# A change to a kernel

A Trainium2 kernel in raw Bass. Each change is traced through the code before it is run; then its result is given, and at the end why.

## The inputs

The reference program's inputs, by name, type and shape:

~~~text
x: float32 [6250, 96]
src: int32 [106250]
dst: int32 [106250]
edge_attr_17: float32 [106250, 17]
edge_attr_96: float32 [106250, 96]
L0_gnn_W1: float32 [96, 17]
L0_gnn_b1: float32 [96]
L0_gnn_W2: float32 [96, 96]
L0_gnn_b2: float32 [96]
L0_gnn_Ws: float32 [96, 96]
L0_gnn_bs: float32 [96]
L0_gnn_Wn: float32 [96, 96]
L0_gnn_bn: float32 [96]
L1_gnn_W_self1: float32 [96, 96]
L1_gnn_W_neigh1: float32 [96, 96]
L1_gnn_b1: float32 [96]
L1_gnn_W_self2: float32 [96, 96]
L1_gnn_W_neigh2: float32 [96, 96]
L1_gnn_b2: float32 [96]
L2_gnn_Wq: float32 [96, 96]
L2_gnn_bq: float32 [96]
L2_gnn_Wk: float32 [96, 96]
L2_gnn_bk: float32 [96]
L2_gnn_We: float32 [96, 96]
L2_gnn_be: float32 [96]
L2_gnn_Wv: float32 [96, 96]
L2_gnn_bv: float32 [96]
L3_gnn_Wl1: float32 [96, 96]
L3_gnn_bl1: float32 [96]
L3_gnn_Wr1: float32 [96, 96]
L3_gnn_Wl2: float32 [96, 96]
L3_gnn_bl2: float32 [96]
L3_gnn_Wr2: float32 [96, 96]
~~~

## The kernel

This version passes the check below. Parts that the changes do not touch are left out, as marked.

~~~python
import concourse.bass as bass
from concourse import mybir
from contextlib import ExitStack
F32 = mybir.dt.float32
BF16 = mybir.dt.bfloat16
I32 = mybir.dt.int32
ALU = mybir.AluOpType
ACT = mybir.ActivationFunctionType
AX = mybir.AxisListType
P = 128
D = 96
ATTR = 17
HEADS = 8
HD = D // HEADS
N = 6250
E = 106250
TILES = -(-N // P)
NP = TILES * P
T = 4
GE = T * P
SLOTS = 4
BODIES = -(-E // (GE * SLOTS))
GROUPS = BODIES * SLOTS
EP = GROUPS * GE
WIN = 64
WIDE = 448
WIDES = NP // WIDE
TILE_LAG = 5
AHEAD = 2
HIGH = D + HEADS
EPS = 1e-5
BLOCK = 16
BLOCKS = P // BLOCK
BT = 3
CODES = BLOCK * TILES
RING = 4
CHUNKS = 4
PIECES = BLOCKS
PIECE_K = [TILES * g // PIECES for g in range(PIECES + 1)]
PARTS = 3
CREDIT = 4
GATED, SAGE, ATTEND = "gated", "sage", "attend"
ROUNDS = [(GATED, "first"), (SAGE, "hidden"), (SAGE, "project"), (ATTEND, "attended"),
          (SAGE, "hidden"), (SAGE, "output")]
LAYER_SRC = {"first": "x", "hidden": "x", "project": "h", "output": "h"}
NORMED = [r for r, (_, n) in enumerate(ROUNDS) if n != "hidden"]
BLENDED = [r for r, (_, n) in enumerate(ROUNDS) if n in ("hidden", "project", "output")]
SUMMED = [2, 5]
HIDDEN = [r for r, (_, n) in enumerate(ROUNDS) if n == "hidden"]
WEIGHTED = [r for r, (k, _) in enumerate(ROUNDS) if k != SAGE]
BUILD = 1
LOADING = [2, 4, 5]
BEFORE = {1: 0, 2: 1, 4: 3, 5: 4}
CODE_STEPS = 5
SERVED = {0: 1, 1: 2, 3: 4, 4: 5}
RUNS = {
    True: dict(edge=WEIGHTED, own=[0], kept=[0, 2, 3], stored=[5], turned=[0, 1, 2, 3, 4]),
    False: dict(edge=list(range(6)), own=[r for r, (_, n) in enumerate(ROUNDS) if n != "attended"],
                kept=[0, 1, 2, 3, 4], stored=[0, 1, 3, 4, 5], turned=[2]),
}
W_NAMES = ["gate2", "self0", "bias0", "neigh0", "selfs1", "neigh1", "selfs2", "neigh2", "edge",
           "key", "value", "query", "selfs4", "neigh4", "selfs5", "neigh5"]
W_COL = {n: i * (D + 1) for i, n in enumerate(W_NAMES)}
W_WIDTH = len(W_NAMES) * (D + 1) + 1
ROUND_W = {1: ("selfs1", "neigh1"), 2: ("selfs2", "neigh2"), 4: ("selfs4", "neigh4"), 5: ("selfs5", "neigh5")}
C_IDENT, C_IOTA, C_WIDE, C_LIMIT = 0, P, P + WIDE, P + WIDE + WIDES
C_EPS = C_LIMIT + BODIES
C_NODE = C_EPS + 1
C_SHIFT = C_NODE + 1
C_CUM = C_SHIFT + TILES * BLOCKS
C_TRI = C_CUM + BLOCKS + 1
C_WIDTH = C_TRI + TILES
def build(nc, x, src, dst, dst_next, pairs, codes, dst_row, base, attr17, attr96, gate1, weights, consts, out):
    with ExitStack() as ctx:
        def sb(name, shape, dt=F32):
            return ctx.enter_context(nc.sbuf_tensor(name, shape, dt))
        def sem(name):
            return ctx.enter_context(nc.semaphore(name))
        table = {r: nc.dram_tensor(f"table{r}", (NP, D), F32).ap() for r in (0, 1, 3, 4)}
        table_kv = nc.dram_tensor("table_kv", (NP, 2 * D), F32).ap()
        table_q = nc.dram_tensor("table_q", (NP, D), F32).ap()
        table_qp = nc.dram_tensor("table_qp", (NP, PARTS * D), BF16).ap()
        matrix = nc.dram_tensor("matrix", (NP, NP), BF16).ap()
        block_starts = nc.dram_tensor("block_starts", (TILES, BLOCKS), I32).ap()
# ... lines 85 to 137 left out
        before = sb("before", [TILES, BLOCKS + 1])
# ... lines 139 to 169 left out
        bank = [ctx.enter_context(nc.psum_tensor(f"bank{i}", [P, 512], F32)) for i in range(8)]
        PRODUCT = [bank[4], bank[5]]
        TURN, NODE = bank[6], bank[7]
# ... lines 173 to 195 left out
        node_made = sem("node_made"); node_kept = sem("node_kept"); table_stored = sem("table_stored")
# ... lines 197 to 203 left out
        chunk_summed = sem("chunk_summed"); folded = sem("folded"); acc_cleared = sem("acc_cleared")
        served_summed = sem("served_summed"); served_kept = sem("served_kept"); y_part_made = sem("y_part_made")
        kv_stored = sem("kv_stored"); q_stored = sem("q_stored")
        ident = con[:, C_IDENT:C_IDENT + P]
        def w(name, k=D + 1, n=D):
            return wts[0:k, W_COL[name]:W_COL[name] + n]
        plan = {}
        def group(r, b, q, of=None, back=0):
            k = (of or plan["edge"]).index(r)
            return b * SLOTS + (k * GROUPS + q + 1 + CREDIT - back)
        def tile(r, j, of=None, back=0):
            k = r if of is None else of.index(r)
            return j + (k * TILES + 1 + CREDIT - back)
        def body(r, b, of=None, back=0):
            k = (of or plan["edge"]).index(r)
            return b + (k * BODIES + 1 - back)
        def block_of(j, g):
            return j * BLOCKS + (g + 1 + CREDIT)
        def hot_of(j, g, i, back=0):
            return j * (BLOCKS * BT) + (g * BT + i + 1 + CREDIT - back)
        def chunk_of(r, j, c=CHUNKS - 1):
            return j * CHUNKS + (BLENDED.index(r) * TILES * CHUNKS + c + 1)
        def loads_of(r, p, half):
            return half * 16 + (LOADING.index(r) * ((TILES + 1 - p) // 2) + 1) * 16
        def y_step(r, j, n):
            return j * 4 + (list(SERVED).index(r) * TILES * 4 + CREDIT + 1 + n)
        def q_part(j, step):
            return j * 5 + (CREDIT + 1 + step)
        def window(r, b, q, v, back=0):
            return b * (SLOTS * WIDES) + v + ((r * GROUPS + q) * WIDES + 1 + CREDIT - back)
        def start(eng, *sems):
            for s in sems:
                eng.sem_inc(s, CREDIT)
        def passed(eng):
            eng.sem_inc(waits_passed[eng.engine], 1)
        def schedule(eng, r, near, groups, nodes):
            if near:
                with eng.Fori(0, TILE_LAG) as b:
                    groups(b, lambda place: None)
                with eng.Fori(TILE_LAG, BODIES) as b:
                    groups(b, lambda place: nodes(place, b - TILE_LAG, b))
                for j in range(BODIES - TILE_LAG, TILES):
                    for place in range(SLOTS + 1):
                        nodes(place, j, BODIES)
            else:
                with eng.Fori(0, BODIES) as b:
                    groups(b, lambda place: None)
                with eng.Fori(0, TILES - 1) as j:
                    for place in range(SLOTS + 1):
                        nodes(place, j, BODIES)
                for place in range(SLOTS + 1):
                    nodes(place, TILES - 1, BODIES)
        def dense(eng, r, step):
            lag = 1 if r == BUILD else 0
            def at(s, parity, half):
                def j(back):
                    if isinstance(s, int) and not 0 <= s - back < TILES:
                        return None
                    n = s - back if isinstance(s, int) else half * 2 + (parity - back)
                    return n, (parity - back) % 2, half + (parity - back) // 2
                step(j, lag)
            for s in range(4):
                at(s, s % 2, s // 2)
            with eng.Fori(2, TILES // 2) as half:
                for parity in range(2):
                    at(half * 2 + parity, parity, half)
            for s in range(TILES - TILES % 2, TILES + lag + 2):
                at(s, s % 2, s // 2)
        def window_starts(eng, b):
            _, starts = nc.values_load_multi_w_load_instructions(
                base_int[0:1, bass.ds(b * SLOTS, SLOTS)], engines=[eng.engine], min_val=0, max_val=NP - WIN)
            return starts
        def either(eng, program):
            eng.wait_ge(ready, 1)
            near = eng.value_load(near_flag[0:1, 0:1], min_val=0, max_val=1)
            with eng.If(near):
                plan.update(RUNS[True])
                program(True)
            with eng.Else():
                plan.update(RUNS[False])
                program(False)
        block = ctx.enter_context(nc.Block())
        @block.sync
        def _(sp):
# ... lines 288 to 299 left out
            def find_starts():
                sp.wait_ge(starts_made, 3)
                sp.dma_start(block_starts, starts_int[:, :]).then_inc(starts_stored, 16)
                sp.wait_ge(starts_stored, 16)
                sp.dma_start(starts_row[:, :], block_starts.rearrange("(o j) b -> o (j b)", o=1)).then_inc(starts_landed, 16)
                sp.wait_ge(starts_landed, 16)
            def build(j, lag):
                if j(0):
                    n, p, half = j(0)
                    if not isinstance(n, int) or n >= 2:
                        sp.wait_ge(code_step, n * CODE_STEPS + (CREDIT - CODE_STEPS))
                    for g in range(0, BLOCKS, 4):
                        _, four = nc.values_load_multi_w_load_instructions(
                            starts_row[0:1, slice(n * BLOCKS + g, n * BLOCKS + g + 4) if isinstance(n, int) else bass.ds(n * BLOCKS + g, 4)],
                            engines=[sp.engine], min_val=0, max_val=2 * EP)
                        for i in range(4):
# ... lines 316 to 319 left out
            def store(n, p, half):
                sp.wait_ge(block_kept, block_of(n, BLOCKS - 1))
                rows_at = slice(n * P, (n + 1) * P) if isinstance(n, int) else bass.ds(n * P, P)
                sp.dma_start(matrix[rows_at, :], strip[p][:, 0:NP]).then_inc(strip_stored[p], 16)
            def load(r):
                def step(j, lag):
                    if not j(0):
                        return
                    n, p, half = j(0)
                    rows_at = slice(n * P, (n + 1) * P) if isinstance(n, int) else bass.ds(n * P, P)
                    for c in range(CHUNKS):
                        if isinstance(n, int) and n < 2:
                            sp.wait_ge(*last_use[r])
                        else:
                            sp.wait_ge(chunk_summed, chunk_of(r, n, c) - 2 * CHUNKS)
                        cols = slice(PIECE_K[2 * c] * P, PIECE_K[2 * c + 2] * P)
                        sp.dma_start(strip[p][:, cols], matrix[rows_at, cols]).then_inc(chunk_landed[p][c], 16)
                return step
            def program(near):
                for r, (kind, _) in enumerate(ROUNDS):
                    if kind == SAGE:
                        if near and r == BUILD:
                            find_starts()
                            dense(sp, r, build)
                            for p in range(2):
                                sp.wait_ge(strip_stored[p], 16 * ((TILES + 1 - p) // 2))
                        elif near:
                            dense(sp, r, load(r))
                        continue
                    if kind == ATTEND:
                        sp.wait_ge(q_stored, 16 * TILES + 16)
                    with sp.Fori(0, BODIES) as b:
                        starts = window_starts(sp, b) if kind == ATTEND and near else None
                        for q in per:
                            if kind == GATED:
                                sp.wait_ge(hidden_summed, group(r, b, q, [0], SLOTS))
                                sp.dma_start(attr_n[q][:, :], attr17[:, bass.ds((b * SLOTS + q) * GE, GE)]).then_inc(attr_landed[q], 16)
                            else:
                                sp.wait_ge(weights_summed, group(r, b, q, WEIGHTED, SLOTS))
                                sp.dma_start(attr_w[q][0:D, :], attr96[:, bass.ds((b * SLOTS + q) * GE, GE)]).then_inc(attr_landed[q], 16)
                                if near:
                                    sp.wait_ge(onehot_t_made, group(r, b, q, [r], SLOTS))
                                    sp.dma_start(dst_wide[q][:, :], dst_row[:, bass.ds((b * SLOTS + q) * GE, GE)].partition_broadcast(WIN)).then_inc(dst_wide_landed[q], 16)
                                    sp.wait_ge(query_summed, group(r, b, q, [r], SLOTS))
                                    sp.dma_start(q_win[q][:, :], table_qp[bass.ds(starts[q], WIN), :]).then_inc(q_win_landed[q], 16)
                sp.wait_ge(table_stored, 16 * TILES * len(plan["stored"]) + 16)
            either(sp, program)
        @block.gpsimd
        def _(pool):
            def program(near):
                for r in plan["edge"]:
                    kind = ROUNDS[r][0]
                    if kind == ATTEND and near:
                        pool.wait_ge(chunk_summed, chunk_of(r - 1, TILES - 1))
                        nc.gpsimd.memset(acc[:, :], 0.0).then_inc(acc_cleared, 1)
                    if kind == ATTEND:
                        pool.wait_ge(kv_stored, 16 * TILES + 16)
                        pool.wait_ge(q_stored, 16 * TILES + 16)
                    elif r:
                        pool.wait_ge(table_stored, 16 * TILES * (plan["stored"].index(r - 1) + 1) + 16)
                    width = 2 * D if kind == ATTEND else D
                    with pool.Fori(0, BODIES) as b:
                        for q in per:
                            pool.wait_ge(idx_staged, group(r, b, q))
                            passed(pool)
                            for t in range(T):
                                pool.indirect_dma_start(
                                    out=rows[q][:, t * width:(t + 1) * width], out_offset=None, in_=gathered_from[r],
                                    in_offset=bass.IndirectOffsetOnAxis(ap=staged[q][:, t:t + 1], axis=0),
                                ).then_inc(rows_landed[q], 16)
                            if kind == ATTEND and not near:
                                pool.wait_ge(products_made, group(r, b, q, [r], 1))
                                passed(pool)
                                for t in range(T):
                                    pool.indirect_dma_start(
                                        out=q_rows[:, t * D:(t + 1) * D], out_offset=None, in_=table_q,
                                        in_offset=bass.IndirectOffsetOnAxis(ap=staged_dst[q][:, t:t + 1], axis=0),
                                    ).then_inc(q_rows_landed, 16)
            either(pool, program)
        @block.scalar
        def _(act):
            start(act, idx_staged, exp_made, acc_staged, acc_zeroed, x_staged,
                  x_turn_made, root_made, node_kept, new_turn_made, kvq_made, block_kept, served_kept)
            for s in (table_stored, kv_stored, q_stored):
                act.sem_inc(s, 16)
            def at(j, size):
                return slice(j * size, (j + 1) * size) if isinstance(j, int) else bass.ds(j * size, size)
            def deviation(r, j):
                if r in NORMED:
                    act.wait_ge(moments_made, tile(r, j, NORMED))
                    act.wait_ge(node_made, tile(r, j, back=1))
                    nc.scalar.activation(root[:, :], moments[:, 1:2], ACT.Sqrt, bias=con[:, C_EPS:C_EPS + 1]).then_inc(root_made, 1)
            def keep(r, j, near):
                what = ROUNDS[r][1]
                act.wait_ge(node_made, tile(r, j))
                if r in plan["kept"]:
                    passed(act)
                    kept = hs_all if what == "hidden" else xs_all
                    nc.scalar.copy(kept[:, at(j, D)], new_tile[:, :]).then_inc(node_kept, 1)
                if r in plan["stored"]:
                    k = N - j * P if isinstance(j, int) and what == "output" and j == TILES - 1 else P
                    act.dma_start(stored_to[r][slice(j * P, j * P + k) if isinstance(j, int) else bass.ds(j * P, k), :],
                                  new_tile[0:k, :]).then_inc(table_stored, 16)
            def turn(r, j):
                act.wait_ge(new_turned, tile(r, j, plan["turned"]))
                nc.scalar.copy(new_turn[0:D, :], TURN[0:D, 0:P]).then_inc(new_turn_made, 1)
            def serve(r, j, near):
                if r in SERVED:
                    act.wait_ge(served_summed, tile(r, j, list(SERVED)))
                    act.wait_ge(y_part_made, y_step(r, j, -1))
                    passed(act)
                    nc.scalar.copy(own_all[:, at(j, D)], NODE[:, 0:D])
                    nc.scalar.copy(y_tile[:, :], NODE[:, D:2 * D]).then_inc(served_kept, 1)
                    return
                act.wait_ge(kvq_summed, tile(r, j, [r]))
                act.wait_ge(kv_stored, 16 * j + 16)
                act.wait_ge(q_stored, 16 * j + 16)
                nc.scalar.copy(kvq_tile[:, 0:2 * D], NODE[:, 0:2 * D])
                nc.scalar.mul(kvq_tile[:, 2 * D:3 * D], NODE[:, 2 * D:3 * D], float(HD) ** -0.5).then_inc(kvq_made, 1)
                act.wait_ge(kvq_made, tile(r, j, [r]))
                act.dma_start(table_kv[at(j, P), :], kvq_tile[:, 0:2 * D]).then_inc(kv_stored, 16)
                if not near:
                    act.dma_start(table_q[at(j, P), :], kvq_tile[:, 2 * D:3 * D]).then_inc(q_stored, 16)
            def store_q(j):
                act.wait_ge(q_part_made, q_part(j, 4))
                act.dma_start(table_qp[at(j, P), :], q_parts[:, :, :].rearrange("p k d -> p (k d)")).then_inc(q_stored, 16)
            def strips(r):
                def step(j, lag):
                    for g in range(BLOCKS):
                        done, ready_tile = j(lag + 1), j(lag + 2)
                        if g == 1 and ready_tile and r in plan["turned"]:
                            turn(r, ready_tile[0])
                        if g == 3 and done:
                            deviation(r, done[0])
                        if g == 4 and ready_tile and r in plan["turned"]:
                            serve(r, ready_tile[0], True)
                        if g == 6 and done:
                            keep(r, done[0], True)
                        if r == BUILD and j(0):
                            n, p, half = j(0)
                            if g == 0:
                                if not isinstance(n, int) or n >= 2:
                                    act.wait_ge(chunk_summed, chunk_of(r, n) - 2 * CHUNKS)
                                    act.wait_ge(strip_stored[p], half * 16)
                            act.wait_ge(hot_summed, hot_of(n, g, BT - 1))
                            to = strip[p].rearrange("p (k d) -> p k d", d=P)
                            for h in range(2):
                                ins = nc.scalar.copy(to[:, :, g * BLOCK + h * BLOCK // 2:g * BLOCK + (h + 1) * BLOCK // 2],
                                                     bank[2 * (g % 2) + h][:, 0:CODES // 2].rearrange("p (d k) -> p k d", k=TILES))
                            ins.then_inc(block_kept, 1)
                    if r == 2 and j(lag + 2):
                        store_q(j(lag + 2)[0])
                return step
            def groups(r, near):
                kind = ROUNDS[r][0]
                def run(b, node):
                    for q in per:
                        node(q)
                        n = q + AHEAD
                        act.wait_ge(group_summed, group(r, b, n, back=SLOTS))
                        passed(act)
                        cols = bass.ds((b * SLOTS + n) * T, T)
                        if not near:
                            nc.scalar.copy(staged_dst[n % SLOTS][:, :], dst_idx[:, cols])
                        nc.scalar.copy(staged[n % SLOTS][:, :], src_idx[:, cols]).then_inc(idx_staged, 1)
                        if kind == ATTEND:
                            act.wait_ge(capped_made, group(r, b, q, [r]))
                            act.wait_ge(group_summed, group(r, b, q, back=SLOTS))
                            nc.scalar.activation(msg[q][:, :, D:HIGH], capped[q % 2][:, :, :], ACT.Exp).then_inc(exp_made, 1)
                    node(SLOTS)
                return run
            def nodes(r, near):
                what = ROUNDS[r][1]
                operand = hs_all if LAYER_SRC.get(what) == "h" else xs_all
                def run(place, j, b):
                    cols = slice(j * P, (j + 1) * P) if isinstance(j, int) else bass.ds(j * P, P)
                    feats = slice(j * D, (j + 1) * D) if isinstance(j, int) else bass.ds(j * D, D)
                    if place == 0:
                        act.wait_ge(group_added, group(r, b, 0, back=1))
                        act.wait_ge(node_made, tile(r, j, back=1))
                        passed(act)
                        nc.scalar.copy(acc_tile[:, :], acc[:, cols]).then_inc(acc_staged, 1)
                        if r in plan["own"]:
                            nc.scalar.copy(x_tile[:, :], operand[:, feats]).then_inc(x_staged, 1)
                    if place == 1 and not near:
                        act.wait_ge(acc_staged, tile(r, j, plan["edge"]))
                        passed(act)
                        nc.scalar.copy(acc[:, cols], zeros[0:HIGH, :]).then_inc(acc_zeroed, 1)
                    if place == 1 and r in plan["own"]:
                        act.wait_ge(x_turned, tile(r, j, plan["own"]))
                        nc.scalar.copy(x_turn[0:D, :], TURN[0:D, 0:P]).then_inc(x_turn_made, 1)
                    if place == 3:
                        deviation(r, j)
                    if place == SLOTS:
                        keep(r, j, near)
                        if r in plan["turned"]:
                            turn(r, j)
                            serve(r, j, near)
                return run
            def program(near):
                for q in range(AHEAD):
                    if not near:
                        nc.scalar.copy(staged_dst[q][:, :], dst_idx[:, q * T:(q + 1) * T])
                    nc.scalar.copy(staged[q][:, :], src_idx[:, q * T:(q + 1) * T]).then_inc(idx_staged, 1)
                act.wait_ge(x_landed, 16)
                for r in range(len(ROUNDS)):
                    if r in plan["edge"]:
                        schedule(act, r, near, groups(r, near), nodes(r, near))
                    else:
                        dense(act, r, strips(r))
            either(act, program)
        @block.vector
        def _(dve):
            start(dve, hidden_made, onehot_t_made, q_part_made, onehot_made, msg_made, group_added, key_scaled, products_made, score_summed, score_low,
                  capped_made, wide_rel_made, wide_hot_made, wide_added, degree_made, averaged_made, blended, resid_made, stats_made,
                  moments_made, rstd_made, denom_made, inv_denom_made, attended, node_made,
                  code_step, hot_made, folded, y_part_made)
            nc.vector.memset(zeros[:, :], 0.0)
            nc.vector.memset(x_turn[D:D + 1, :], 1.0)
            nc.vector.memset(new_turn[D:D + 1, :], 1.0)
            for i in range(2):
                nc.vector.memset(hidden[i][D:D + 1, :], 1.0)
            for q in per:
                nc.vector.memset(attr_w[q][D:D + 1, :], 1.0)
                nc.vector.memset(msg[q][:, :, D:D + 1], 1.0)
            nc.vector.memset(worst[:, 6:7], 0.0).then_inc(cleared, 1)
            dve.wait_ge(cleared, 1)
            steps = [0]
            def then(ins):
                steps[0] += 1
                ins.then_inc(prep, 1)
                dve.wait_ge(prep, steps[0])
# ... lines 552 to 556 left out
            then(nc.vector.tensor_copy(dst_f[:, :], dst_idx[:, 0:GROUPS * T]))
            by_body = [P, BODIES, SLOTS * T]
            then(nc.vector.tensor_tensor(rel[:, :].rearrange("p (b t) -> p b t", t=SLOTS * T),
                                         dst_f[:, :].rearrange("p (b t) -> p b t", t=SLOTS * T),
                                         con[:, C_LIMIT:C_LIMIT + BODIES].unsqueeze(2).to_broadcast(by_body), ALU.subtract))
            then(nc.vector.tensor_reduce(worst[:, 0:1], rel[:, :], AX.X, ALU.min))
            then(nc.vector.tensor_tensor(rel[:, :].rearrange("p (g t) -> p g t", t=T),
# ... lines 564 to 583 left out
            iota = con[:, C_IOTA:C_IOTA + WIDE]
            def groups(r, near):
                kind = ROUNDS[r][0]
                high = {GATED: D + 1, SAGE: D, ATTEND: HIGH}[kind]
                def hot(b, q):
                    dve.wait_ge(group_summed, group(r, b, q, back=SLOTS))
                    nc.vector.tensor_tensor(
                        onehot[q][:, :, :], iota[:, 0:WIN].unsqueeze(1).to_broadcast([P, T, WIN]),
                        rel[:, bass.ds((b * SLOTS + q) * T, T)].unsqueeze(2).to_broadcast([P, T, WIN]),
                        ALU.is_equal).then_inc(onehot_made, 1)
                def hide(b, q):
                    dve.wait_ge(hidden_summed, group(r, b, q, [0]))
                    dve.wait_ge(weights_summed, group(r, b, q, WEIGHTED, 2))
                    nc.vector.tensor_scalar(hidden[q % 2][0:D, :], bank[q % 2][0:D, :], wts[0:D, W_WIDTH - 1:W_WIDTH],
                                            0.0, ALU.add, ALU.max).then_inc(hidden_made, 1)
                def hot_t(b, q):
                    dve.wait_ge(dst_wide_landed[q], body(r, b, [r]) * 16)
                    dve.wait_ge(query_summed, group(r, b, q, [r], 2))
                    nc.vector.tensor_scalar(onehot_t[q % 2][:, :], dst_wide[q][:, :], win_node[:, bass.ds(b * SLOTS + q, 1)],
                                            None, ALU.is_equal).then_inc(onehot_t_made, 1)
                def gate(b, q):
                    dve.wait_ge(weights_summed, group(r, b, q, WEIGHTED))
                    dve.wait_ge(rows_landed[q], body(r, b) * (16 * T))
                    dve.wait_ge(group_summed, group(r, b, q, back=SLOTS))
                    nc.vector.tensor_tensor(msg[q][:, :, 0:D], bank[2 + q % 2][:, 0:T * D].rearrange("p (t d) -> p t d", d=D),
                                            rows[q][:, 0:T * D].rearrange("p (t d) -> p t d", d=D),
                                            ALU.mult).then_inc(msg_made, 1)
# ... lines 611 to 638 left out
                def add(b, q, starts):
                    dve.wait_ge(group_summed, group(r, b, q))
                    dve.wait_ge(group_added, group(r, b, q, back=1))
                    at = acc[0:high, bass.ds(starts[q], WIN)]
                    nc.vector.tensor_tensor(at, at, bank[4 + q % 2][0:high, 0:WIN], ALU.add).then_inc(group_added, 1)
                def add_wide(b, q):
                    with dve.Fori(0, WIDES) as v:
                        dve.wait_ge(wide_summed, window(r, b, q, v, 1))
                        nc.vector.tensor_scalar(wide_rel[:, :], dst_f[:, bass.ds((b * SLOTS + q) * T, T)],
# ... lines 648 to 657 left out
                    dve.sem_inc(group_added, 1)
                def run(b, node):
                    starts = window_starts(dve, b) if near else None
                    def ahead(q):
                        if near and kind == ATTEND:
                            hot_t(b, q)
                        if kind == GATED:
                            hide(b, q)
                        if near:
                            hot(b, q)
                    ahead(0)
                    for q in per:
                        if q + 1 < SLOTS:
                            ahead(q + 1)
                        if kind == GATED:
                            gate(b, q)
                        if kind == ATTEND:
                            attend_scores(b, q)
                        if kind == ATTEND and near and q:
                            attend_values(b, q - 1)
                        behind = 2 if kind == ATTEND else 1
                        if near and q >= behind:
                            add(b, q - behind, starts)
                        if not near:
                            if kind == ATTEND:
                                attend_values(b, q)
                            add_wide(b, q)
                        node(q)
                    if near:
                        if kind == ATTEND:
                            attend_values(b, SLOTS - 1)
                            add(b, SLOTS - 2, starts)
                        add(b, SLOTS - 1, starts)
                    node(SLOTS)
                return run
            def nodes(r, near):
                what = ROUNDS[r][1]
                def sums(j, parity=None):
                    one = slice(j, j + 1) if isinstance(j, int) else bass.ds(j, 1)
                    feats = slice(j * D, (j + 1) * D) if isinstance(j, int) else bass.ds(j * D, D)
                    if r in plan["edge"]:
                        dve.wait_ge(node_summed, tile(r, j, plan["edge"]))
# ... lines 700 to 756 left out
                def finish(j):
                    if r in NORMED:
                        dve.wait_ge(root_made, tile(r, j, NORMED))
                        nc.vector.reciprocal(rstd[:, :], root[:, :]).then_inc(rstd_made, 1)
                        dve.wait_ge(rstd_made, tile(r, j, NORMED))
                    stored_now = stored_before(plan["stored"], r, j)
                    dve.wait_ge(table_stored, stored_now)
                    dve.wait_ge(node_kept, kept_before(plan["kept"], r, j))
                    if r in plan["turned"]:
                        dve.wait_ge(new_turned, tile(r, j, plan["turned"], 1))
                    elif near:
                        dve.wait_ge(new_turned, TILES * len(plan["turned"]) + CREDIT)
                    if what == "hidden":
                        nc.vector.tensor_scalar(new_tile[:, :], blend[:, :], 0.0, None, ALU.max).then_inc(node_made, 1)
                    else:
                        nc.vector.tensor_scalar(new_tile[:, :], resid[:, :], moments[:, 0:1], rstd[:, 0:1],
                                                ALU.subtract, ALU.mult).then_inc(node_made, 1)
                def split_q(j):
                    def step(ins, n):
                        ins.then_inc(q_part_made, 1)
                        dve.wait_ge(q_part_made, q_part(j, n))
# ... lines 778 to 784 left out
                    step(nc.vector.tensor_copy(q_parts[:, 2, :], q_rest[:, 1, :]), 4)
                def split_y(j):
                    def step(ins, n):
                        ins.then_inc(y_part_made, 1)
                        dve.wait_ge(y_part_made, y_step(r, j, n))
                    y = y_of[SERVED[r]]
                    part = [y[:, slice((j * PARTS + k) * D, (j * PARTS + k + 1) * D) if isinstance(j, int)
                              else bass.ds(j * (PARTS * D) + k * D, D)] for k in range(PARTS)]
                    dve.wait_ge(served_kept, tile(r, j, list(SERVED)))
                    step(nc.vector.tensor_copy(part[0], y_tile[:, :]), 0)
                    step(nc.vector.tensor_tensor(y_rest[:, :], y_tile[:, :], part[0], ALU.subtract), 1)
                    step(nc.vector.tensor_copy(part[1], y_rest[:, :]), 2)
                    step(nc.vector.tensor_tensor(part[2], y_rest[:, :], part[1], ALU.subtract), 3)
                def served(j):
                    if what == "project":
                        split_q(j)
                    elif r in SERVED:
                        split_y(j)
                def run(place, j, b):
                    if place == 2:
                        sums(j)
                    if place == 3:
                        finish(j)
                    if place == SLOTS and near:
                        served(j)
                run.sums, run.finish, run.served = sums, finish, served
                return run
            def find_starts():
                def then_start(ins, n):
                    ins.then_inc(starts_made, 1)
                    dve.wait_ge(starts_made, n)
                dve.wait_ge(degrees_turned, 1)
                nc.vector.tensor_copy(before[:, :], TURN[0:TILES, 0:BLOCKS + 1]).then_inc(starts_made, 1)
                dve.wait_ge(degrees_turned, 2)
                nc.vector.tensor_copy(tiles_before[:, :], TURN[0:TILES, 0:1]).then_inc(starts_made, 1)
                dve.wait_ge(starts_made, 2)
                nc.vector.tensor_scalar(starts_int[:, :], before[:, 0:BLOCKS], tiles_before[:, 0:1], 2.0, ALU.add,
                                        ALU.mult).then_inc(starts_made, 1)
            def code_edges(n, p, half):
                count = [0]
                def step(ins):
                    count[0] += 1
                    ins.then_inc(code_step, 1)
                    dve.wait_ge(code_step, n * CODE_STEPS + (CREDIT + count[0]))
                edges = pair[p][:, :].rearrange("p (e c) -> p e c", c=2)
                shift = slice(C_SHIFT + n * BLOCKS, C_SHIFT + (n + 1) * BLOCKS) if isinstance(n, int) else bass.ds(n * BLOCKS + C_SHIFT, BLOCKS)
                dve.wait_ge(pair_landed[p], half * (16 * BLOCKS) + 16 * BLOCKS)
                step(nc.vector.tensor_scalar(high_int[:, :], edges[:, :, 0], 7, None, ALU.arith_shift_right))
# ... lines 833 to 839 left out
            def strips(r):
                node = nodes(r, True)
                def step(j, lag):
                    if r == BUILD and j(0):
                        code_edges(*j(0))
                    for g in range(BLOCKS):
                        done, ready_tile = j(lag + 1), j(lag + 2)
                        if g == 0 and done:
                            node.sums(done[0], done[1])
                        if g == 4 and done:
                            node.finish(done[0])
                        if g == 6 and ready_tile:
                            node.served(ready_tile[0])
                        if r == BUILD and j(0):
                            n, p, half = j(0)
                            for i in range(BT):
                                slot, e = (g * BT + i) % RING, g * BT + i
                                dve.wait_ge(hot_summed, hot_of(n, g, i, RING))
                                nc.vector.tensor_scalar(low_hot[slot], con[:, C_IOTA:C_IOTA + P], low[p][:, e:e + 1], None, ALU.is_equal)
                                nc.vector.tensor_scalar(code_hot[slot], code_iota[:, :], code[p][:, e:e + 1], None,
                                                        ALU.is_equal).then_inc(hot_made, 1)
                return step
            def program(near):
                for r in range(len(ROUNDS)):
                    if near and r == BUILD:
                        find_starts()
                    if r not in plan["edge"]:
                        dense(dve, r, strips(r))
                        continue
                    if near:
                        if r:
                            dve.wait_ge(acc_cleared, 1)
                    elif r:
                        dve.wait_ge(acc_zeroed, TILES * r + CREDIT)
                    schedule(dve, r, near, groups(r, near), nodes(r, near))
            either(dve, program)
        @block.tensor
        def _(pe):
            start(pe, hidden_summed, weights_summed, group_summed, query_summed, wide_summed,
                  x_turned, node_summed, new_turned, kvq_summed, hot_summed, served_summed)
            pe.wait_ge(prep, 22)
            nc.tensor.transpose(TURN[0:1, 0:P], worst[:, 6:7], ident).then_inc(worst_turned, 1)
            def groups(r, near):
                kind = ROUNDS[r][0]
                high = {GATED: D + 1, SAGE: D, ATTEND: HIGH}[kind]
                def edge_hidden(b, q):
                    pe.wait_ge(attr_landed[q], body(r, b, WEIGHTED) * 16)
                    pe.wait_ge(hidden_made, group(r, b, q, [0], 2))
                    nc.tensor.matmul(bank[q % 2][0:D, :], w_gate1[:, :], attr_n[q][:, :], start=True,
                                     stop=True).then_inc(hidden_summed, 1)
                def edge_weights(b, q):
                    if kind == GATED:
                        pe.wait_ge(hidden_made, group(r, b, q, [0]))
                        pe.wait_ge(msg_made, group(r, b, q, WEIGHTED, 2))
                        lhs, rhs, to = hidden[q % 2], w("gate2"), bank[2 + q % 2]
                    else:
                        pe.wait_ge(attr_landed[q], body(r, b, WEIGHTED) * 16)
                        pe.wait_ge(key_scaled, group(r, b, q, [r], 2))
                        lhs, rhs, to = attr_w[q], w("edge"), bank[q % 2]
                    for t in range(T):
                        mm = nc.tensor.matmul(to[:, t * D:(t + 1) * D], lhs[:, t * P:(t + 1) * P], rhs, start=True, stop=True)
                    mm.then_inc(weights_summed, 1)
# ... lines 902 to 910 left out
                def summed(q, t):
                    return rows[q][:, t * D:(t + 1) * D] if kind == SAGE else msg[q][:, t, 0:high]
                def have_messages(b, q):
                    if kind == SAGE:
                        pe.wait_ge(rows_landed[q], body(r, b) * (16 * T))
                    else:
                        pe.wait_ge(msg_made, group(r, b, q, WEIGHTED))
# ... lines 918 to 925 left out
                def sum_wide(b, q):
                    have_messages(b, q)
                    passed(pe)
                    with pe.Fori(0, WIDES) as v:
                        pe.wait_ge(wide_hot_made, window(r, b, q, v))
                        pe.wait_ge(wide_added, window(r, b, q, v, 1))
# ... lines 932 to 937 left out
                def ahead(b, q):
                    if kind == GATED:
                        edge_hidden(b, q)
                    if kind == ATTEND:
                        edge_weights(b, q)
                        if near:
                            edge_queries(b, q)
                def run(b, node):
                    ahead(b, 0)
                    for q in per:
                        node(q)
                        if q + 1 < SLOTS:
                            ahead(b, q + 1)
                        if kind == GATED:
                            edge_weights(b, q)
                        if near and kind != SAGE and q:
                            sum_group(b, q - 1)
                        if near and kind == SAGE:
                            sum_group(b, q)
                        if not near:
                            sum_wide(b, q)
                    if near and kind != SAGE:
                        sum_group(b, SLOTS - 1)
                    node(SLOTS)
                return run
            def nodes(r, near):
                what = ROUNDS[r][1]
                def run(place, j, b):
                    if place == 1 and r in plan["own"]:
                        pe.wait_ge(x_staged, tile(r, j, plan["own"]))
                        nc.tensor.transpose(TURN[0:D, 0:P], x_tile[:, :], ident).then_inc(x_turned, 1)
                    if place == 2:
                        pe.wait_ge(acc_staged, tile(r, j, plan["edge"]))
                        pe.wait_ge(node_made, tile(r, j, back=1))
                        if what == "attended":
                            nc.tensor.transpose(NODE[:, 0:HIGH], acc_tile[:, :], ident[0:HIGH, 0:HIGH]).then_inc(node_summed, 1)
                            return
                        pe.wait_ge(x_turn_made, tile(r, j, plan["own"]))
                        if what == "first":
                            nc.tensor.matmul(NODE[:, 0:D + 1], x_turn[:, :], w("self0", n=D + 1), start=True, stop=False)
                            nc.tensor.matmul(NODE[:, 0:D + 1], acc_tile[0:D + 1, :], w("neigh0", n=D + 1), start=False,
                                             stop=True).then_inc(node_summed, 1)
                        else:
                            if what == "project":
                                pe.wait_ge(kvq_made, tile(r, j, [r], 1))
                            own, neigh = ROUND_W[r]
                            nc.tensor.matmul(NODE[:, 0:D], x_turn[:, :], w(own), start=True, stop=True)
                            nc.tensor.matmul(NODE[:, D:2 * D], acc_tile[0:D, :], w(neigh, k=D), start=True,
                                             stop=True).then_inc(node_summed, 1)
                    if place == SLOTS and r in plan["turned"]:
                        turn(r, j)
                        serve(r, j)
                return run
            def turn(r, j):
                pe.wait_ge(node_made, tile(r, j))
                pe.wait_ge(new_turn_made, tile(r, j, plan["turned"], 1))
                nc.tensor.transpose(TURN[0:D, 0:P], new_tile[:, :], ident).then_inc(new_turned, 1)
            def serve(r, j):
                pe.wait_ge(new_turn_made, tile(r, j, plan["turned"]))
                if r in SERVED:
                    pe.wait_ge(served_kept, tile(r, j, list(SERVED), 1))
                    own, neigh = ROUND_W[SERVED[r]]
                    nc.tensor.matmul(NODE[:, 0:D], new_turn[:, :], w(own), start=True, stop=True)
                    nc.tensor.matmul(NODE[:, D:2 * D], new_turn[:, :], w(neigh), start=True, stop=True).then_inc(served_summed, 1)
                    return
                pe.wait_ge(kvq_made, tile(r, j, [r], 1))
                for i, name in enumerate(("key", "value", "query")):
                    mm = nc.tensor.matmul(NODE[:, i * D:(i + 1) * D], new_turn[:, :], w(name), start=True, stop=True)
                mm.then_inc(kvq_summed, 1)
            def find_starts():
                pe.wait_ge(degree_made, TILES + CREDIT)
                nc.tensor.matmul(TURN[0:TILES, 0:BLOCKS + 1], deg_all[:, :], con[:, C_CUM:C_CUM + BLOCKS + 1], start=True,
                                 stop=True).then_inc(degrees_turned, 1)
                pe.wait_ge(starts_made, 1)
                nc.tensor.matmul(TURN[0:TILES, 0:1], con[0:TILES, C_TRI:C_TRI + TILES], before[:, BLOCKS:BLOCKS + 1], start=True,
                                 stop=True).then_inc(degrees_turned, 1)
            def strips(r):
                def build_block(n, p, g):
                    pe.wait_ge(block_kept, block_of(n, g) - 2)
                    for i in range(BT):
                        slot = (g * BT + i) % RING
                        pe.wait_ge(hot_made, hot_of(n, g, i))
                        for h in range(2):
                            mm = nc.tensor.matmul(bank[2 * (g % 2) + h][:, 0:CODES // 2], low_hot[slot],
                                                  code_hot[slot][:, h * CODES // 2:(h + 1) * CODES // 2], start=(i == 0), stop=(i == BT - 1))
                        mm.then_inc(hot_summed, 1)
                def multiply(n, p, half, piece):
                    if piece == 0:
                        if isinstance(n, int) and n == 0:
                            pe.wait_ge(y_part_made, y_step(BEFORE[r], TILES - 1, 3))
                        pe.wait_ge(folded, tile(r, n, BLENDED, 2))
                        if r == BUILD:
                            pe.wait_ge(block_kept, block_of(n, BLOCKS - 1))
                    if r != BUILD and piece % 2 == 0:
                        pe.wait_ge(chunk_landed[p][piece // 2], loads_of(r, p, half))
                    for k in range(PIECE_K[piece], PIECE_K[piece + 1]):
                        mm = nc.tensor.matmul(PRODUCT[p][:, 0:PARTS * D], strip[p][:, k * P:(k + 1) * P],
                                              y_of[r][:, k * PARTS * D:(k + 1) * PARTS * D], start=(k == 0), stop=(k == TILES - 1))
                    if piece % 2:
                        mm.then_inc(chunk_summed, 1)
                def step(j, lag):
                    ready_tile = j(lag + 2) if r in plan["turned"] else None
                    for g in range(PIECES):
                        if r == BUILD and j(0):
                            build_block(j(0)[0], j(0)[1], g)
                        if g == 0 and ready_tile:
                            turn(r, ready_tile[0])
                        if g == 3 and ready_tile:
                            serve(r, ready_tile[0])
                        if j(lag):
                            multiply(*j(lag), g)
                return step
            def program(near):
                for r in range(len(ROUNDS)):
                    if near and r == BUILD:
                        find_starts()
                    if r in plan["edge"]:
                        schedule(pe, r, near, groups(r, near), nodes(r, near))
                    else:
                        dense(pe, r, strips(r))
            either(pe, program)
def before_tile(of, r, j):
    whole = len([k for k in of if k < r]) * TILES
    return j + whole if r in of else whole
def stored_before(of, r, j):
    n = before_tile(of, r, j)
    return n * 16 + 16
def kept_before(of, r, j):
    return before_tile(of, r, j) + CREDIT
def kernel(**inputs):
    import numpy as np
    import concourse.bacc as _bacc
    from concourse.bass_utils import run_bass_kernel_spmd as _run
    v = {k: np.asarray(a) for k, a in inputs.items()}
    f = np.float32
    def by_tile(a, fill):
        a = np.concatenate([a, np.full(EP - E, fill, a.dtype)])
        a = a.reshape(GROUPS * T, P).T
        return np.ascontiguousarray(np.concatenate([a, a[:, :AHEAD * T]], axis=1))
    dst = np.concatenate([v["dst"], np.full(EP - E, NP - 1, v["dst"].dtype)])
    packed = np.zeros((D + 1, W_WIDTH), f)
    def put(name, matrix, bias=None):
        packed[0:D, W_COL[name]:W_COL[name] + D] = matrix
        if bias is not None:
            packed[D, W_COL[name]:W_COL[name] + D] = bias
    put("gate2", v["L0_gnn_W2"].T, v["L0_gnn_b2"])
# ... lines 1084 to 1103 left out
    con[:, C_WIDE:C_WIDE + WIDES] = np.arange(WIDES, dtype=f) * WIDE
    con[:, C_LIMIT:C_LIMIT + BODIES] = (np.arange(BODIES, dtype=f) - (TILE_LAG - 1)) * P
    con[:, C_EPS] = EPS
    con[:, C_NODE] = np.arange(P, dtype=f)
# ... lines 1108 to 1115 left out
    arrays = {
# ... lines 1117 to 1121 left out
        "codes": np.tile(np.arange(CODES, dtype=np.float16), (P, 1)),
# ... lines 1123 to 1131 left out
    args = {n: nc.dram_tensor(f"in_{n}", a.shape, mybir.dt.from_np(a.dtype), kind="ExternalInput").ap()
            for n, a in arrays.items()}
    out = nc.dram_tensor("out_x", (N, D), F32, kind="ExternalOutput").ap()
# ... lines 1135 to 1138 left out
~~~

## The check

Each version is built for the chip and then run in the instruction-level simulator with its race detector on. The run must end, and the outputs must be finite and agree with the reference within bounds. A version can fail by a data race, a semaphore race, a deadlock, NaN or inf, wrong values, a read of memory that it has not written, or a refusal by the build. The simulator fills memory that was never written with NaN and refuses most reads of bytes that still belong to an earlier tile.

## Change 1, to the kernel above

~~~diff
--- before.py
+++ after.py
@@ -236,23 +236,36 @@
                 eng.sem_inc(s, CREDIT)
         def passed(eng):
             eng.sem_inc(waits_passed[eng.engine], 1)
-        def schedule(eng, r, near, groups, nodes):
+        def schedule(eng, r, near, groups, nodes, served):
             if near:
+                def places(j, b):
+                    def run(place):
+                        if not isinstance(j, int) or j:
+                            served(place, j - 1)
+                        nodes(place, j, b)
+                    return run
                 with eng.Fori(0, TILE_LAG) as b:
                     groups(b, lambda place: None)
-                with eng.Fori(TILE_LAG, BODIES) as b:
+                with eng.Fori(TILE_LAG, TILE_LAG + 1) as b:
                     groups(b, lambda place: nodes(place, b - TILE_LAG, b))
+                with eng.Fori(TILE_LAG + 1, BODIES) as b:
+                    groups(b, places(b - TILE_LAG, b))
                 for j in range(BODIES - TILE_LAG, TILES):
                     for place in range(SLOTS + 1):
+                        places(j, BODIES)(place)
+                for place in range(SLOTS + 1):
+                    served(place, TILES - 1)
+            else:
+                def whole(j):
+                    for place in range(SLOTS + 1):
                         nodes(place, j, BODIES)
-            else:
+                    for place in range(SLOTS + 1):
+                        served(place, j)
                 with eng.Fori(0, BODIES) as b:
                     groups(b, lambda place: None)
                 with eng.Fori(0, TILES - 1) as j:
-                    for place in range(SLOTS + 1):
-                        nodes(place, j, BODIES)
-                for place in range(SLOTS + 1):
-                    nodes(place, TILES - 1, BODIES)
+                    whole(j)
+                whole(TILES - 1)
         def dense(eng, r, step):
             lag = 1 if r == BUILD else 0
             def at(s, parity, half):
@@ -443,6 +456,13 @@
             def store_q(j):
                 act.wait_ge(q_part_made, q_part(j, 4))
                 act.dma_start(table_qp[at(j, P), :], q_parts[:, :, :].rearrange("p k d -> p (k d)")).then_inc(q_stored, 16)
+            def served(r, near):
+                def run(place, j):
+                    if r in plan["turned"] and place == 0:
+                        turn(r, j)
+                    if r in plan["turned"] and place == 1:
+                        serve(r, j, near)
+                return run
             def strips(r):
                 def step(j, lag):
                     for g in range(BLOCKS):
@@ -512,9 +532,6 @@
                         deviation(r, j)
                     if place == SLOTS:
                         keep(r, j, near)
-                        if r in plan["turned"]:
-                            turn(r, j)
-                            serve(r, j, near)
                 return run
             def program(near):
                 for q in range(AHEAD):
@@ -524,7 +541,7 @@
                 act.wait_ge(x_landed, 16)
                 for r in range(len(ROUNDS)):
                     if r in plan["edge"]:
-                        schedule(act, r, near, groups(r, near), nodes(r, near))
+                        schedule(act, r, near, groups(r, near), nodes(r, near), served(r, near))
                     else:
                         dense(act, r, strips(r))
             either(act, program)
@@ -805,8 +822,6 @@
                         sums(j)
                     if place == 3:
                         finish(j)
-                    if place == SLOTS and near:
-                        served(j)
                 run.sums, run.finish, run.served = sums, finish, served
                 return run
             def find_starts():
@@ -871,7 +886,9 @@
                             dve.wait_ge(acc_cleared, 1)
                     elif r:
                         dve.wait_ge(acc_zeroed, TILES * r + CREDIT)
-                    schedule(dve, r, near, groups(r, near), nodes(r, near))
+                    node = nodes(r, near)
+                    schedule(dve, r, near, groups(r, near), node,
+                             lambda place, j: node.served(j) if near and place == 3 else None)
             either(dve, program)
         @block.tensor
         def _(pe):
@@ -969,6 +986,8 @@
                     if place == 2:
                         pe.wait_ge(acc_staged, tile(r, j, plan["edge"]))
                         pe.wait_ge(node_made, tile(r, j, back=1))
+                        if near and r in SERVED:
+                            pe.wait_ge(served_kept, tile(r, j, list(SERVED), 1))
                         if what == "attended":
                             nc.tensor.transpose(NODE[:, 0:HIGH], acc_tile[:, :], ident[0:HIGH, 0:HIGH]).then_inc(node_summed, 1)
                             return
@@ -984,8 +1003,12 @@
                             nc.tensor.matmul(NODE[:, 0:D], x_turn[:, :], w(own), start=True, stop=True)
                             nc.tensor.matmul(NODE[:, D:2 * D], acc_tile[0:D, :], w(neigh, k=D), start=True,
                                              stop=True).then_inc(node_summed, 1)
-                    if place == SLOTS and r in plan["turned"]:
+                return run
+            def served(r, near):
+                def run(place, j):
+                    if r in plan["turned"] and place == 0:
                         turn(r, j)
+                    if r in plan["turned"] and place == 1:
                         serve(r, j)
                 return run
             def turn(r, j):
@@ -1052,7 +1075,7 @@
                     if near and r == BUILD:
                         find_starts()
                     if r in plan["edge"]:
-                        schedule(pe, r, near, groups(r, near), nodes(r, near))
+                        schedule(pe, r, near, groups(r, near), nodes(r, near), served(r, near))
                     else:
                         dense(pe, r, strips(r))
             either(pe, program)
~~~

### Trace

1. The diff, in order.
 - `schedule` gains `served`. Near: body `b` runs `served(place, j-1)` before `nodes(place, j, b)`, with a one-trip loop for tile 0 and a trailing `served` pass. Far: `whole(j)` runs nodes, then served.
 - ACT `served`: `turn` at place 0, `serve` at place 1. Touches TURN, NODE, `new_turn`, `own_all`, `y_tile`, `new_turn_made`, `served_kept`. The place SLOTS calls are removed.
 - DVE: `served(j)` leaves place SLOTS; `node.served` is called at place 3 (`y_tile`, `y_part_made`).
 - PE: new wait on `served_kept` at place 2 when near; `turn`/`serve` move to places 0 and 1.
 - The three `schedule` calls pass the new argument.

2. Trip counts. TILES = 49, BODIES = 52, TILE_LAG = 5. The loops cover b = 0..4 (no tile), b = 5 (tile 0, no served), b = 6..51 (tiles 1..46, served 0..45). The tail has j = 47 with served 46, j = 48 with served 47, then served 48. Each tile is served exactly once. In the loop `j - 1` is `b - 6`, which starts at 0, so `bass.ds((j-1)*96, 96)` never goes negative. On DVE the `split_y` slice starts at `(j-1)*288`, also 0 or more.

3. Which rounds are affected. Near: `edge` is [0, 3], both in `turned` and in SERVED. Far: only round 2 is turned. There `whole` keeps keep, turn, serve in the same engine order as the removed calls, and DVE serves nothing because of `if near and place == 3`. The far path is unchanged in instruction order.

4. TURN in round 0, body of tile j. PE place 0 transposes `new_tile` of j-1. ACT place 0 copies it and increments `new_turn_made`. Could PE's `x_tile` transpose at place 1 overwrite TURN during that copy? In PE's place 1, `served` comes first, and `serve` waits `new_turn_made, tile(r, j-1, turned)`. For j = 1 that is 0 + 1 + 4 = 5, which is the start 4 plus one copy. The transpose for x follows that wait, so the copy is over.

5. The reverse case: ACT's `x_turn` copy of TURN at place 1 against PE's next `turn(j)` in the following body. PE place 2 waits `x_turn_made, tile(r, j, own)` before it gets there. In round 3 there is no own transpose, and `turn` waits `new_turn_made` with back 1. The bank stays ordered.

6. NODE. PE serve(j-1) writes both halves at place 1. The earlier DVE reads of NODE, in `sums(j-1)`, precede `finish(j-1)` on DVE, and `turn(j-1)` waited for `node_made`. Part of `sums` is left out, so only this ordering is used.

7. Does tile j's matmul at place 2 overwrite NODE while ACT copies the served pair? ACT's place 1 copies `NODE[:, 0:D]` and then `NODE[:, D:2*D]`, whose completion increments `served_kept`. PE now waits `served_kept, tile(r, j, list(SERVED), 1)`. Round 0, j = 1: 1 + 0 + 1 + 4 - 1 = 5, which is the start 4 plus tile 0. Round 3 has index 2; j = 0: 98 + 4 = 102, met by 4 + 49 + 49 from rounds 0 and 1. At j = 48 it is 150, which is 102 + 48 served tiles. The Trainium skill's PSUM page makes a same-bank overlap of two engines an error whatever the columns, so this wait is what matters. It covers the `attended` transpose too, because it stands before that branch.

8. `y_tile`. ACT serve(j-1) waits `y_step(r, j-1, -1)` = 4(j-1) + 4 plus the round base, so the four steps of j-2. DVE ran those at place 3 of the previous body. `split_y(j-1)` waits `served_kept, tile(r, j-1)`. For j-1 = 0 in round 0: 5, after ACT's first copy. Ordered both ways.

9. `new_tile`. It now lives into the next body. Its PE reader is `turn(j-1)` at place 0, and DVE's `finish(j)` waits `new_turned, tile(r, j, turned, 1)`. The keep copy is covered by `node_kept`. `finish(j)` sits after `node.served(j-1)` at place 3, a DVE-local order that touches other buffers.

10. `new_turn`. ACT overwrites it in `turn(j)` after `new_turned` for j, incremented by a transpose issued after serve(j-1)'s two matmuls. The skill's TensorE page says MATMULs complete in program order, so those reads are over. `acc_tile` and `x_tile` are rewritten at place 0 after `node_made` for j-1, which still follows the place 2 matmuls that depend on them.

11. Could the new order deadlock in the attention round? ACT place 0 waits PE's `turn(j-1)`, which needs `node_made` from DVE's previous body and `new_turn_made` for j-2. PE then issues `ahead(b, 1)`; DVE has both `ahead` calls before `attend_scores(0)`, so ACT's Exp for q = 0 can be fed. ACT place 1 waits `served_summed`; PE place 1 stands before `sum_group(b, 0)` and needs only earlier ACT increments.

12. PE then needs `msg_made` for group 0, from `attend_values(b, 0)` at DVE q = 1, fed by ACT's Exp(0), which is already issued before ACT place 1. PE place 2 needs `served_kept` from ACT place 1. DVE's `sums` at place 2 needs PE place 2. ACT place 3 needs the moments from it, and DVE place 3 needs `root_made`. No edge points back. Internals of `attend_scores`, `edge_queries` and `sum_group` are partly left out; the printed waits close.

13. The gated round. PE place 1 follows `edge_weights(b, 0)`, which needs `hidden_made` for group 0. DVE produces it without any served step. Rows for groups 0 and 1 were staged in the previous body, since AHEAD is 2. ACT stages group 2 after place 0, needing `group_summed` only of the previous body. PE's `x_staged` wait at place 1 is fed by ACT place 0. No loop forms.

14. Round ends. After round 0, PE's trailing served(48) waits `new_turn_made` for tile 48 before `find_starts` writes TURN. DVE's trailing place 3 splits y of tile 48, and `multiply` for n = 0 waits `y_step(BEFORE[r], 48, 3)`, whose value is unchanged. NODE is next written by a dense `serve`, which waits `served_kept` with back 1, so after the tile 48 copy. The definition of `last_use` for the strip loads is left out and cannot be checked; no strip access is moved by the diff.

15. Names. The DVE lambda reads `node`, bound just before the call and consumed within it. `served` in PE and ACT is defined before `program` runs. No buffer or semaphore is added, and `passed(act)` occurs as often as before.

16. Weighing. Every moved access keeps a two-way order, and the wait graph has no cycle on printed lines. The riskiest new access is the place 2 matmul into NODE over the previous tile's served result, closed by the added `served_kept` wait with value j + 4 in round 0. The remaining doubt is the left-out `last_use` and `sums`. The forecast is a pass.

Verdict before the run: it passes the check (chance of passing: 88 in 100).

### Result

The version passed the check.

## Why change 1 passed

A near version failed with a data race:

~~~text
PsumBankConflict: PSUM bank conflict (core 0): PE WRITE(bank7) and the earlier Activation READ(bank7) both use PSUM bank 7, partitions 0-31, and nothing orders them: the earlier instruction is Activation instruction #1933 and engine PE is only synchronized with Activation instructions through #1931.
Prior Instruction I-3123 : ACT TensorCopy out=[dt.float32@y_tile_set:[[96, 128], [1, 96]]] in=[dt.float32@bank7_set+96:[[512, 128], [1, 96]]]  update:S[served_kept]++1
[cut]
~~~

From that version to this one:

~~~diff
--- before.py
+++ after.py
@@ -987,4 +987,6 @@
                         pe.wait_ge(acc_staged, tile(r, j, plan["edge"]))
                         pe.wait_ge(node_made, tile(r, j, back=1))
+                        if near and r in SERVED:
+                            pe.wait_ge(served_kept, tile(r, j, list(SERVED), 1))
                         if what == "attended":
                             nc.tensor.transpose(NODE[:, 0:HIGH], acc_tile[:, :], ident[0:HIGH, 0:HIGH]).then_inc(node_summed, 1)
~~~

The easiest place to break is bank 7 (`NODE`). Serving the previous tile now happens at place 1 of the next body: PE writes `NODE` and ACT copies it to `own_all` and `y_tile`. PE writes `NODE` again at place 2. The added `pe.wait_ge(served_kept, tile(r, j, list(SERVED), 1))` requires the previous tile's `y_tile` copy to be complete.

The near version lacks only that wait. Its message names a PE write to bank 7 against ACT #1933, the `y_tile` copy that increments `served_kept`, with PE synchronized only through #1931. The PE instruction and the round are cut off. Most likely it is round 3's `attended` transpose. Round 3 has no `x_turn_made` wait, and its `acc_staged` increment comes from place 0, before the copy. In round 0, ACT issues `serve` before its place 1 `x_turn` copy, so the `x_turn_made` wait already comes behind the `y_tile` copy in ACT's FIFO.

The rule, from the message and the skill's PSUM page, is that two engines may not use one bank and quadrant unordered. The value fits: round 3, tile 0 waits for 2 * 49 + 4 = 102, and tile 1 for 103.

On a chip. No chip run of this version is shown, and a pass in the simulator leaves that open.

The trace in hindsight. The forecast was right. Step 7 decided it: it found the hazard and the added line, and its values 5, 102 and 150 recount correctly. Step 16 is false in placing the closure, "closed by the added `served_kept` wait with value j + 4 in round 0": the value is right, but `x_turn_made` already orders that round. The line is needed in round 3, where the value is j + 102. Step 7 covered that round through its `attended` remark. Steps 6, 12 and 14 leaned on partly left-out `sums`, `attend_scores`, `edge_queries`, `sum_group` and `last_use`. The pass settles the doubts about `last_use` and `sums` for the simulator run only.

To carry over. When the draining of a shared PSUM bank is moved into the next iteration, check in each round kind that the next PE write to that bank waits for the last drain copy. A wait that covers one round through a later ACT copy may be absent in another.
